# A change to a kernel

A Trainium2 kernel in raw Bass. Each change is traced through the code before it is run; then its result is given, and at the end why.

## The inputs

From the reference program:

~~~python
kernel_name = 'mk_recurrent_d1_jaxref_r8_23be85'
~~~

The reference program's inputs, by name, type and shape:

~~~text
L0_attn_hidden_states: float32 [2, 1024, 512]
L0_attn_w_qkv: float32 [1536, 512]
L0_attn_q_ln_w: float32 [512]
L0_attn_q_ln_b: float32 [512]
L0_attn_k_ln_w: float32 [512]
L0_attn_k_ln_b: float32 [512]
L0_attn_w_out: float32 [512, 512]
L0_ffn_lora_A: float32 [8, 16, 512]
L0_ffn_lora_B: float32 [8, 512, 16]
L0_ffn_W: float32 [512, 512]
L0_ffn_bias: float32 [512]
L0_ffn_lora_weights: float32 [8]
~~~

## The kernel

This version passes the check below. Parts that the changes do not touch are left out, as marked.

~~~python
from contextlib import ExitStack
import concourse.bass as bass
from concourse import mybir
F32 = mybir.dt.float32
F32R = mybir.dt.float32r
BF16 = mybir.dt.bfloat16
ALU = mybir.AluOpType
ACT = mybir.ActivationFunctionType
AX = mybir.AxisListType
P = 128
B, S, D = 2, 1024, 512
H = 32
HD = D // H
DC = D // P
TILES = B * S // P
GT = 4
GROUPS = TILES // GT
SB = S // P
CLIP = 8.0
LN_EPS = 1e-5
NR, LR = 8, 16
LORA_SCALE = 32 / LR
QH = 4
QUADS = B * H // QH
BUFS = 3
PARTS = 3
N_ALIBI = 4 * PARTS
HALF = 64
TERMS = [(0, 0), (0, 1), (1, 0)]
R_DOT = N_ALIBI
R_MAX = R_DOT + len(TERMS) * HD
K_MAX = R_MAX
R_LOW = R_MAX + 2
K_EXP = R_LOW + 1
CW = 512
MASKED = -1e30
# ... lines 37 to 42 left out
def unit_cols(u):
    c, kb = UNITS[u]
    q0 = max(CW * c, P * kb)
    return q0, CW * (c + 1) - q0
# ... lines 47 to 49 left out
def unit_pairs(u):
    return 2 if unit_cols(u)[1] > CW // 2 else 1
# ... lines 52 to 54 left out
    return sum(is_diag(x) for x in range(u))
MAX = [[(0, 0, 0), (0, 4, 1), (1, 0, 0), (1, 4, 1)], [(0, 1, 0), (1, 1, 0)],
       [(0, 2, 0)], [(1, 2, 0)], [(0, 3, 0)], [(1, 3, 0)],
       [(0, 4, 0)], [(1, 4, 0)], [(0, 5, 0)], [(1, 5, 0)], [(0, 5, 1), (1, 5, 1)], [(0, 6, 0)], [(1, 6, 0)],
       [(0, 6, 1)], [(1, 6, 1)], [(0, 7, 0)], [(1, 7, 0)], [(0, 7, 1)], [(1, 7, 1)]]
NMAX, END0, END1 = len(MAX), 5, len(MAX) - 1
def piece_cols(qb, kc):
    return min(CW, P * (qb + 1) - CW * kc)
HEAD = 5
TURN_R, NRED = 19, NMAX + 1
FIRST, LAST = QUADS, 0
def slot_at(r):
    i = HEAD + r - (r > TURN_R)
    return 1 + i // NMAX, i % NMAX
def slot_of_end(end):
    return next(r for r in range(NRED) if r != TURN_R and slot_at(r)[1] == end)
def has_slot(left, r):
# ... lines 72 to 78 stand in the diff
        for n in unit:
            out.append(range(done, done + n))
            done += n
    assert done == NRED
    return out
# ... lines 84 to 91 left out
HEAD_ROWS = 0
# ... lines 93 to 95 left out
RING = 7
def places():
    exp_at, rows_at, red_at, owner, n_exp = {}, {}, {}, {}, 0
    at = 0
    for u in range(NU):
# ... lines 101 to 104 left out
        for j in range(2):
# ... lines 106 to 110 left out
            for r in SPREAD[2 * u + j]:
                red_at[r] = at
                for g in range(2):
                    owner[at] = ("red", 2 * r + g)
                    at += 1
    return exp_at, rows_at, red_at, owner, n_exp
EXP_AT, ROWS_AT, RED_AT, OWNER, FULL_E = places()
PLACES = -(-len(OWNER) // RING) * RING
# ... lines 119 to 121 left out
def has_place(left, at):
    if at not in OWNER:
        return False
    kind, number = OWNER[at]
    if kind == "red":
        return has_slot(left, number // 2)
    if at in ROWS_AT.values():
        return has_rows(left, 0 if ROWS_AT[0] == at else 1)
    return has_unit(left, max(u for (u, j), first in EXP_AT.items() if first <= at))
def count(left, kind, at=PLACES):
    return sum(OWNER[x][0] == kind for x in range(at) if has_place(left, x))
def exp_base(n, left):
    if left == FIRST:
        return HEAD_ROWS
    if left == LAST:
        return HEAD_ROWS + count(FIRST, "exp") + (QUADS - 2) * FULL_E + count(1, "exp") + FULL_E - count(2, "exp")
    return n * FULL_E + HEAD_ROWS + count(FIRST, "exp")
def red_base(n, left):
    if left == FIRST:
        return HEAD
    if left == LAST:
        return HEAD + (QUADS - 1) * NRED + count(1, "red") // 2
    return (n + 1) * NRED + HEAD
# ... lines 145 to 150 left out
assert RED_AT[TURN_R] % RING + 1 < RING
assert count(BUFS, "exp") == FULL_E == count(2, "exp") and count(2, "red") == 2 * NRED
assert all(has_place(FIRST, at) for at in range(PLACES - 2 * RING, PLACES) if at in OWNER)
def build(nc, x_in, w_qkv, q_w, q_b, k_w, k_b, w_out, lora_a, lora_b, ffn_w, ffn_bias, lora_w, alibi, out):
    with ExitStack() as ctx:
        sem = lambda name: ctx.enter_context(nc.semaphore(name))
        sb = lambda name, shape, dt: ctx.enter_context(nc.sbuf_tensor(name, shape, dt))
        scratch = {(t, part): nc.dram_tensor(f"{t}{part + 1}_scratch", [B, D, S], F32R, kind="Internal").ap()
                   for t in "qk" for part in range(2)}
        alibi_r = nc.dram_tensor("alibi_scratch", [2, H, N_ALIBI, S], F32R, kind="Internal").ap()
        psum = ctx.enter_context(nc.psum_tensor("psum", [P, 8, 512], F32))
        bank = [psum[:, i, :] for i in range(8)]
        v_all = sb("v_all", [P, QUADS, SB, QH * HD], F32)
        z_all = sb("z_all", [P, TILES, D], F32)
# ... lines 165 to 177 stand in the diff
        staged = sem("staged")
        av = attn[:, :, :, :].rearrange("p (b m) k f -> p b m k f", b=B)
        def stage(pool, n, i, t):
            pool.tensor_copy(at[t % 2].rearrange("p (m f) -> p m f", f=QH * HD),
                             av[:, bass.ds((i >> 1) % B, 1), :, bass.ds((i % 2) * TB + t, 1), :]
                             .rearrange("p a m k f -> p (a m k) f")).then_inc(staged, 1)
        qT = [qT0] + [sb(f"qT{i}", [P, 2, S], F32R) for i in range(1, BUFS)]
        kT = [kT0] + [sb(f"kT{i}", [P, 2, S], F32R) for i in range(1, BUFS)]
# ... lines 186 to 192 stand in the diff
    FULL0, LO0, STORE0 = 4, 2, 32
    def __init__(self, nc, sem, sb, qk_bank, ident, scratch):
        self.nc, self.qk_bank, self.ident, self.scratch = nc, qk_bank, ident, scratch
        self.qk = [sb(f"qk{i}", [P, 2, 2, D], F32) for i in range(2)]
        self.full = [sb(f"full{i}", [P, 2, 2 * P], F32) for i in range(2)]
# ... lines 198 to 205 left out
    def tensor(self, pe, n, par, k, pair):
        pe.wait_ge(self.qk_norm, (n >> 2) * 2 + 2)
        pe.wait_ge(self.qk_full, 2 * n - 2 + self.FULL0)
        for x in range(2):
            c = 2 * (k % 2) + x
            for t in range(2):
                mm = pe.transpose(self.qk_bank[par][:, (2 * x + t) * P:(2 * x + t + 1) * P],
                                  self.qk[pair][:, k // 2, t, c * P:(c + 1) * P], self.ident[:, :])
        mm.then_inc(self.qk_turned, 1)
    def scalar(self, act, n, par, k, pair):
# ... lines 216 to 225 left out
    def gpsimd(self, pool, n, par, k, pair):
        pool.wait_ge(self.qk_hi, n + 1)
        pool.tensor_tensor(self.part[1][par][:, :, :], self.full[par][:, :, :], self.part[0][par][:, :, :].bitcast(F32),
                           ALU.subtract).then_inc(self.qk_lo, 1)
    def sync(self, sp, n, par, k, pair):
        t, c0 = "qk"[k // 2], 2 * (k % 2)
        row, tok = (n >> 4) % B, (n >> 2) % 4
        for x, (ready, start) in enumerate(((self.qk_hi, 0), (self.qk_lo, self.LO0))):
            sp.wait_ge(ready, n + 1 + start)
            dst = self.scratch[t, x][bass.ds(row, 1), c0 * P:(c0 + 2) * P, bass.ds(tok * 2 * P, 2 * P)].bitcast(F32)
            sp.dma_start(dst.rearrange("a (c p) t -> p (a c) t", p=P), self.part[x][par][:, :, :].bitcast(F32))\
# ... lines 237 to 242 left out
class QuadLoads:
    SEM = 16 * 2 * 2 * (len(TERMS) + 1)
    POSITIONS = 16 * 2 * 2
    def __init__(self, sem, scratch, alibi, alibi_r, ones, low):
        self.scratch, self.alibi, self.alibi_r, self.ones, self.low = scratch, alibi.bitcast(BF16), alibi_r, ones, low
# ... lines 248 to 256 left out
    def load_positions(self, sp, s, q, k):
        for tile, t in ((k, 1), (q, 0)):
            for g in range(2):
                r0 = HALF * g + 1 - t
                sp.dma_start(tile[r0:r0 + N_ALIBI - 1:2, :, :].bitcast(F32),
                             self.alibi_of(t, 1 - t)[0].unsqueeze(1).broadcast_to([N_ALIBI // 2, 2, S])).then_inc(self.loaded[s], 16)
    def load(self, sp, n, s, tile, t):
        for g in range(2):
            r0 = HALF * g + t
            slopes = self.alibi_of(t, t).rearrange("(m p g) r s -> g m r p s", p=2, g=2)[g]
            sp.dma_start(tile[r0:r0 + N_ALIBI - 1:2, :, :].bitcast(F32), slopes[bass.ds(n % (H // QH), 1)]
                         .rearrange("a r p s -> (a r) p s")).then_inc(self.loaded[s], 16)
            for j, term in enumerate(TERMS):
                src = self.scratch["qk"[t], term[t]].bitcast(F32).rearrange("b (m p g d) s -> g (b m) d p s", p=2, g=2, d=HD)[g]
                r1 = HALF * g + R_DOT + HD * j
                sp.dma_start(tile[r1:r1 + HD, :, :].bitcast(F32), src[bass.ds(n, 1)].rearrange("a d p s -> (a d) p s"))\
                  .then_inc(self.loaded[s], 16)
    def low_rows(self, pool):
        for t in range(2):
            for b in range(SB):
# ... lines 277 to 279 left out
    ROWS_SET = 1 + 4 * SB
    ROWS_IN = 16 * 2 * 3
    def load_rows(self, sp, q, k):
        for g in range(2):
            r0 = HALF * g + R_MAX
            sp.dma_start(k[r0:r0 + 2, :, :].bitcast(F32).rearrange("r p (a t) -> r (p a) t", t=P),
                         self.ones[:, :].unsqueeze(1).broadcast_to([2, 2 * SB, P])).then_inc(self.ones_in, 16)
            for tile, t in ((q, 0), (k, 1)):
# ... lines 288 to 294 stand in the diff
        sb = lambda name, shape, dt: ctx.enter_context(nc.sbuf_tensor(name, shape, dt))
        wt_hi = sb("wt_hi", [P, DC, WG * D], F32R)
        wt_lo = sb("wt_lo", [P, DC, WG * D], F32R)
        w_raw = [z_all[:, 2 * GT:3 * GT, :], z_all[:, 3 * GT:4 * GT, :]]
        w_raw += [turner.qk[i][:, :, :, :].rearrange("p a b d -> p (a b) d") for i in range(2)]
# ... lines 300 to 303 left out
        qk, qk_norm = turner.qk, turner.qk_norm
        bias_bc = sb("bias_bc", [P, D], F32)
        la, lbt = z_all[:, GT, :], z_all[:, GT + 1, :]
        lb = z_all[:, GT + 2, :].rearrange("p (t r) -> p t r", t=DC)
        lwb = sb("lwb", [P, NR], F32)
        eps = sb("eps", [P, 1], F32)
        st = sb("st", [P, 3, 6], F32)
# ... lines 311 to 316 stand in the diff
        lora_in = sem("lora_loaded")
        small_in = sem("small_loaded")
        lb_scaled = sem("lora_b_scaled")
        ln_turned = sem("ln_turned")
        ln_scaled = sem("ln_scaled")
# ... lines 322 to 343 left out
        turn_bank = [bank[0], bank[1]]
        out_bank = bank[2:6]
        prep_bank = [bank[6], bank[7]] + out_bank
        xr = x_in.rearrange("b (t p) d -> (b t) p d", p=P)
        w_src = [w_qkv[g * D:(g + 1) * D, :] for g in range(3)] + [ffn_w]
        UP = turner.UP
        LORA, SMALL = 16 * (1 + DC + 1), 16 * 5
        PREP = len(prep_bank)
        vt = v_all[:, :, :, :].rearrange("p (b m) k f -> p b m k f", b=B)
# ... lines 353 to 362 left out
        with nc.Block() as block:
            @block.sync
            def _(sp):
# ... lines 366 to 375 left out
                sp.dma_start(lwb[:, :], lora_w.rearrange("(a n) -> a n", a=1).broadcast_to([P, NR])).then_inc(lora_in, 16)
# ... lines 377 to 380 left out
                sp.dma_start(bias_bc[:, :], ffn_bias.rearrange("(a n) -> a n", a=1).broadcast_to([P, D])).then_inc(small_in, 16)
# ... lines 382 to 385 left out
                def body(g, first, last):
                    for t in range(GT):
# ... lines 388 to 390 left out
                        units(g, t, first, lambda *unit: turner.sync(sp, *unit))
                        if last and t == 1:
                            turner.stored(sp, SB)
                            sp.wait_ge(quad_in.alibi_in, 16)
                            quad_in.load_positions(sp, 0, qT0, kT0)
                            quad_in.load(sp, 0, 0, kT0, 1)
                            quad_in.load(sp, 0, 0, qT0, 0)
                            sp.wait_ge(quad_in.ones_set, quad_in.ROWS_SET)
                            quad_in.load_rows(sp, qT0, kT0)
                groups(sp, body)
            @block.gpsimd
            def _(pool):
                pool.memset(eps[:, :], LN_EPS).then_inc(consts, 1)
                for m, fill in ((ident, 0.0), (mask_q[0], 0.0), (mask_q[1], 0.0)):
                    pool.memset(m[:, :], fill).then_inc(consts, 1)
                for m, fill in zip(mask_k, (MASKED, 0.0)):
                    pool.memset(m[:, :, :], fill).then_inc(consts, 1)
                pool.wait_ge(consts, 6)
                def put(m, row, at, fill):
                    pool.affine_select(out=m, in_=m, compare_op=ALU.not_equal, fill=fill, base=-at,
                                       pattern=[[1, m.shape[1]]], channel_multiplier=-row).then_inc(consts, 1)
                put(ident[:, :], 1, 0, 1.0)
                put(mask_q[0][:, :], 2, 0, 1.0)
                put(mask_q[1][:, :], 2, 0, 1.0)
                for g in range(2):
                    put(mask_k[1][:, g, :], 2, P - P * g + 1, MASKED)
                    pool.affine_select(out=mask_k[0][:, g, :], in_=mask_k[0][:, g, :], compare_op=ALU.is_ge, fill=0.0,
                                       base=P * g - P - 2, pattern=[[1, 2 * P]], channel_multiplier=-2).then_inc(consts, 1)
# ... lines 419 to 424 stand in the diff
                for i in range(2):
                    pool.sem_inc(turner.qk_store[i], turner.STORE0)
                def body(g, first, last):
                    for t in range(GT):
                        units(g, t, first, lambda *unit: turner.gpsimd(pool, *unit))
                groups(pool, body)
            @block.scalar
            def _(act):
                act.sem_inc(turner.qk_full, turner.FULL0)
# ... lines 434 to 453 left out
                def body(g, first, last):
                    for t in range(GT):
# ... lines 456 to 459 left out
                        units(g, t, first, lambda *unit: turner.scalar(act, *unit))
# ... lines 461 to 466 left out
            def _(pe):
                pe.wait_ge(consts, 14)
                def turn_weights(n):
                    g, dc = n // DC, n % DC
# ... lines 471 to 474 left out
                    dst = prep_bank[n % PREP]
                    if g < 3:
                        for t in range(4):
                            mm = pe.transpose(dst[:, t * P:(t + 1) * P], w_raw[g][:, t, dc * P:(dc + 1) * P], ident[:, :])
                    else:
                        pe.wait_ge(lbt_ready, 1)
                        pe.matmul(dst[:, :], la[:, dc * P:(dc + 1) * P], lbt[:, :], start=True, stop=False)
                        for t in range(4):
                            mm = pe.matmul(dst[:, t * P:(t + 1) * P], w_raw[g][:, t, dc * P:(dc + 1) * P], ident[:, :],
                                           start=False, stop=(t == 3))
                    mm.then_inc(w_turned, 1)
                def turn_x(n, t):
                    pe.wait_ge(x_norm, n + 1)
                    for c in range(DC):
                        mm = pe.transpose(turn_bank[t % 2][:, c * P:(c + 1) * P], xt[:, t, c * P:(c + 1) * P], ident[:, :])
                    mm.then_inc(x_turned, 1)
                def project(n, t, which, signal):
                    wcols = slice(which * D, (which + 1) * D)
                    terms = [(xT_hi, wt_hi), (xT_hi, wt_lo), (xT_lo, wt_hi)]
                    for j, (a, w) in enumerate(terms):
                        for c in range(DC):
                            mm = pe.matmul(out_bank[which], a[t % 2][:, c, :], w[:, c, wcols],
                                           start=(j == 0 and c == 0), stop=(j == 2 and c == DC - 1))
                    mm.then_inc(signal, 1)
# ... lines 499 to 501 left out
                for t in range(DC):
                    mm = pe.transpose(turn_bank[1][:, t * P:(t + 1) * P], lb[:, t, :], ident[:, :])
                mm.then_inc(lb_turned, 1)
# ... lines 505 to 511 left out
                pe.transpose(turn_bank[1][:, 0:4 * DC], ln_rows[:, :], ident[0:4 * DC, 0:4 * DC]).then_inc(ln_turned, 1)
# ... lines 513 to 536 left out
            def _(v):
                v.sem_inc(qk_clip, 2)
                v.sem_inc(v_done, 1)
                v.sem_inc(z_done, 1)
                CHAIN = 5
                chained = [0]
                def chain(ins, base):
                    chained[0] += 1
                    ins.then_inc(dve, 1)
                    v.wait_ge(dve, base + chained[0])
                def stats(slot, src, base):
                    chain(v.bn_stats(st[:, slot, :], src), base)
                    v.sem_inc(waited, 1)
                    return v.bn_aggr(mv[:, slot, :], st[:, slot, :])
                def x_stats(t, k, base):
                    v.wait_ge(x_in_sem[t], 16 * k)
                    stats(2, xt[:, t, :], base).then_inc(x_stat, 1)
                def x_normalise(n, t, base):
                    v.wait_ge(x_sd, n + 1)
                    chain(v.reciprocal(rs[:, 2:3], sd[:, 2:3]), base)
                    v.tensor_scalar(xt[:, t, :], xt[:, t, :], mv[:, 2, 0:1], rs[:, 2:3], ALU.subtract, ALU.mult).then_inc(x_norm, 1)
                def x_split(n, par):
                    v.wait_ge(x_hi, n + 1)
                    v.tensor_tensor(xT_lo[par][:, :, :], turn_bank[par][:, :].rearrange("p (c t) -> p c t", c=DC),
                                    xT_hi[par][:, :, :].bitcast(F32), ALU.subtract).then_inc(x_lo, 1)
                def weights_lo(g):
                    for n in range(g * DC, (g + 1) * DC):
                        v.wait_ge(w_hi_done, n + 1)
                        v.tensor_tensor(wt_lo[:, n % DC, g * D:(g + 1) * D], prep_bank[n % PREP][:, :],
                                        wt_hi[:, n % DC, g * D:(g + 1) * D].bitcast(F32), ALU.subtract).then_inc(w_lo_done, 1)
# ... lines 567 to 569 left out
                for t in range(DC):
                    lbv = lb[:, t, :].rearrange("p (n r) -> p n r", n=NR)
                    ins = v.tensor_tensor(lbv, lbv, lwb[:, :].unsqueeze(2).broadcast_to([P, NR, LR]), ALU.mult)
                ins.then_inc(lb_scaled, 1)
# ... lines 574 to 576 left out
                v.tensor_scalar(lbt[:, :], turn_bank[1][:, :], LORA_SCALE, None, ALU.mult).then_inc(lbt_ready, 1)
# ... lines 578 to 581 left out
                for i, scale in enumerate((HD ** -0.5, 1.0)):
                    ins = v.tensor_scalar(turner.ln[:, 2 * i:2 * i + 2, :],
                                          turn_bank[1][:, 2 * i * DC:2 * (i + 1) * DC].rearrange("p (a c) -> p a c", c=DC),
                                          scale, None, ALU.mult)
                ins.then_inc(ln_scaled, 1)
                v.wait_ge(small_in, SMALL)
                before = chained[0]
                def body(g, first, last):
                    for t in range(GT):
                        n = g * GT + t
                        nxt = not (last and t == GT - 1)
                        base = n * CHAIN + before
                        pair = qk[t // 2]
                        chained[0] = 0
                        if nxt:
                            x_stats((t + 1) % GT, g + 1 + (t + 1) // GT, base)
                        for i, ready in ((0, q_out), (1, k_out)):
                            v.wait_ge(ready, n + 1)
                            v.tensor_scalar(pair[:, i, t % 2, :], out_bank[i], -CLIP, CLIP, ALU.max, ALU.min).then_inc(qk_clip, 1)
                            v.wait_ge(qk_clip, 2 * n + i + 3)
                            agg = stats(i, pair[:, i, t % 2, :], base)
                            if i:
                                agg.then_inc(qk_stat, 1)
                            if i == 0 and nxt:
                                x_normalise(n + 1, (t + 1) % GT, base)
                        v.wait_ge(v_out, n + 1)
                        half = g >> 1
                        dst = vt[:, bass.ds(half, 1), :, bass.ds((g % 2) * GT + t, 1), :].rearrange("p a m k f -> p (a m k) f")
                        v.tensor_scalar(dst, out_bank[2].rearrange("p (m f) -> p m f", f=QH * HD), -CLIP, CLIP,
# ... lines 611 to 614 left out
                        chain(v.reciprocal(rs[:, 0:2], sd[:, 0:2]), base)
                        for i in range(2):
                            ins = v.tensor_scalar(pair[:, i, t % 2, :], pair[:, i, t % 2, :], mv[:, i, 0:1], rs[:, i:i + 1],
                                                  ALU.subtract, ALU.mult)
                        ins.then_inc(qk_norm, 1)
                        v.wait_ge(z_out, n + 1)
# ... lines 621 to 627 stand in the diff
        prob = [sb(f"prob{i}", [P, QH, CW], F32) for i in range(NPROB)]
        oT = [sb(f"oT{i}", [P, CW], F32) for i in range(2)]
        top = sb("top", [P, 2, 2, SB + 4], F32)
        top1 = sb("top1", [P, 2, 2, 4], F32)
        mcol = [sb(f"mcol{i}", [P, 2, 2, 2, 4], F32R) for i in range(2)]
        mrow = [sb(f"mrow{i}", [32, P], F32) for i in range(2)]
        inv = sb("inv", [P, 2 * 4, QH], F32)
        warm = sb("warm", [P, 1], F32)
        wo_raw = turner.qk[0][:, :, :, :].rearrange("p a b d -> p (a b) d")
        ring, out_t = bank[0:RING], bank[RING]
        loaded, LOADS, LOADED0 = quad_in.loaded, quad_in.SEM, quad_in.POSITIONS
# ... lines 639 to 641 left out
        red_done = sem("red_done")
        m_joined = sem("m_joined")
        m_high = sem("m_high")
        m_cols = [sem(f"m_cols{c}") for c in range(2)]
        m_in = [sem(f"m_in{c}") for c in range(2)]
        rows_out = sem("rows_out")
# ... lines 648 to 653 stand in the diff
        o_taken = sem("o_taken")
        inv_done = sem("inv_done")
        wo_in = sem("wo_loaded")
        wo_hi_done = sem("wo_hi_done")
        ROWS_SEM = 16 * 4
        ROWS0, PV0 = 64, 16
        turn_after = {0: 0, 1: 1, 2: 2, 3: 3}
        HRING = RING - 1
# ... lines 662 to 672 left out
        def exp_number(n, left, at):
            return exp_base(n, left) + count(left, "exp", at)
        with nc.Block() as block:
            @block.sync
            def _(sp):
                def send_rows(s, c):
                    for g in range(2):
                        for p in range(2):
                            r = HALF * g + R_MAX
                            j = 16 * g + 8 * p
                            sp.dma_start(qT[s][r:r + 2, p, c * CW:(c + 1) * CW].bitcast(F32).rearrange("x (b t) -> x b t", t=P),
                                         mrow[c][j:j + 8, :]).then_inc(m_in[c], 16)
                for k in range(2):
                    turner.sync(sp, *turner.last_pair(k))
                quad_in.load_positions(sp, 1, qT[1], kT[1])
                quad_in.load(sp, 1, 1, kT[1], 1)
                quad_in.load(sp, 1, 1, qT[1], 0)
                for k in range(2, turner.UP):
                    turner.sync(sp, *turner.last_pair(k))
# ... lines 692 to 694 left out
                def step(n, s, i, left):
                    new = (s + 2) % BUFS
                    if 2 <= left < FIRST:
                        sp.wait_ge(exp_done, exp_base(n, left) + 1)
                        sp.sem_inc(seen, 1)
                        quad_in.load(sp, n + 2, new, qT[new], 0)
                    for c in sorted(range(2), key=lambda c: ROWS_U[c]):
# ... lines 702 to 704 left out
                        if left == FIRST and c == 0:
                            for k in range(1, BUFS):
                                quad_in.load_rows(sp, qT[k], kT[k])
                    if left == FIRST:
                        quad_in.load_positions(sp, 2, qT[2], kT[2])
                        turner.stored(sp, TILES)
                        quad_in.load(sp, 2, 2, kT[2], 1)
                    if left == 1:
                        sp.dma_start(wo_raw[:, :, :], w_out.rearrange("(t p) d -> p t d", p=P)).then_inc(wo_in, 16)
                    if BUFS <= left < FIRST:
                        sp.wait_ge(exp_done, exp_number(n, left, EXP_AT[NU1 - 1, unit_pairs(NU1 - 1) - 1]) + 2)
                        sp.sem_inc(seen, 1)
                        quad_in.load(sp, n + BUFS, s, kT[s], 1)
# ... lines 718 to 721 left out
            def _(pool):
                for c in range(2):
                    pool.sem_inc(m_in[c], ROWS0)
                for k in range(2):
                    turner.gpsimd(pool, *turner.last_pair(k))
# ... lines 727 to 729 left out
                def copy_v(n, s):
                    pool.tensor_copy(vq[s][:, :, :, 0:HD], v_all[:, bass.ds(n, 1), :, :]
                                     .rearrange("p a k (h d) -> p (a k) h d", h=QH)).then_inc(v_copied, 1)
                for k in range(2, turner.UP):
                    turner.gpsimd(pool, *turner.last_pair(k))
                def split(c, quad):
                    m = top1[:, :, :, :] if c else top[:, :, :, 0:4]
# ... lines 737 to 739 left out
                    pool.tensor_tensor(lo, m, hi.bitcast(F32), ALU.subtract).then_inc(m_cols[c], 1)
                def splits(n, left, before, after):
                    for r in range(NRED):
                        if r == TURN_R or not has_slot(left, r) or not before <= RED_AT[r] < after:
                            continue
                        quad, k = slot_at(r)
                        if left == LAST or k not in (END0, END1):
# ... lines 747 to 753 stand in the diff
                        split(0 if k == END0 else 1, n + quad)
                def step(n, s, i, left):
                    if left >= 1:
                        if left < FIRST:
                            pool.wait_ge(pv_done, unit_number(n - 2, 0, NU1) + PV0)
                        copy_v(n + 1, (s + 1) % BUFS)
                    done = 0
                    for u in range(NU):
                        if u == NU - 1 or is_diag(u):
                            here = PLACES if u == NU - 1 else EXP_AT[u, unit_pairs(u) - 1]
                            splits(n, left, done, here)
                            done = here
                        if has_unit(left, u) and is_diag(u):
                            pool.wait_ge(exp_done, exp_number(n, left, EXP_AT[u, unit_pairs(u) - 1]) + 2)
                            pool.sem_inc(unit_seen, 1)
# ... lines 769 to 775 stand in the diff
            def _(act):
                def copy_rows(c, number, src):
                    act.wait_ge(rows_out, number + 1)
                    act.activation(mrow[c][:, :], src[0:32, 0:P], ACT.Copy).then_inc(exp_done, 1)
                for k in range(turner.UP):
                    turner.scalar(act, *turner.last_pair(k))
                act.activation(warm[:, :], ident[:, 0:1], ACT.Exp)
                if HEAD_ROWS:
                    copy_rows(0, 0, ring[2 * HEAD % HRING])
# ... lines 785 to 787 left out
                def take_weights(n, left, slots):
                    for r in slots:
                        for x in range(2):
                            if left == LAST and r in WO_SLOTS:
                                act.wait_ge(red_out, red_base(n, left) + r + 1)
                                act.activation(wo_hi[:, 2 * r + x, :], ring[(RED_AT[r] + x) % RING], ACT.Copy).then_inc(wo_hi_done, 1)
                def step(n, s, i, left):
                    for u in range(NU):
                        for c in range(2):
                            if u == ROWS_U[c] and has_rows(left, c):
                                act.wait_ge(m_in[c], (n + ROWS_Q[c]) * ROWS_SEM + ROWS0)
                                copy_rows(c, 2 * n + 2 + HEAD_ROWS + (ROWS_U[c] > ROWS_U[1 - c]), ring[ROWS_AT[c] % RING])
                        if has_unit(left, u):
                            w, np = unit_cols(u)[1], unit_pairs(u)
                            act.wait_ge(pv_done, unit_number(n, left, u) - NPROB + 1 + PV0)
                            for j in range(np):
                                if j == 1:
                                    take_weights(n, left, SPREAD[2 * u])
                                for g in range(2):
                                    src = ring[(EXP_AT[u, j] + g) % RING]
                                    act.wait_ge(exp_out[g], unit_base(n, left) + pairs_before(left, u) + j + 1)
                                    if np == 2:
                                        act.activation(prob[u % NPROB][:, 2 * j + g, 0:w], src[:, 0:w], ACT.Exp).then_inc(exp_done, 1)
                                    else:
                                        act.activation(prob[u % NPROB][:, g:QH:2, 0:w], src[:, 0:2 * w].rearrange("r (p w) -> r p w", p=2),
# ... lines 813 to 820 left out
            def _(pe):
                pe.sem_inc(pv_done, PV0)
                def bank_free(n, left, at):
                    back, of = at - RING, left
                    while True:
                        if back < 0:
                            if of == FIRST:
                                break
                            back, of = back + PLACES, of if of == BUFS else of + 1
                        elif has_place(of, back):
                            break
                        else:
                            back -= RING
                    before = n if of == left and back < at else n - 1
                    if of == FIRST and back < 0:
                        uses = [x for x in range(2 * HEAD + HEAD_ROWS) if x % HRING == at % RING]
                        if at % RING < HRING and uses:
# ... lines 838 to 844 stand in the diff
                    assert before is n or left == BUFS or of == left + 1
                    kind, _ = OWNER[back]
# ... lines 847 to 853 stand in the diff
                    def mask(j, g, dst, cols, start, stop):
                        rows = slice(HALF * g, HALF * (g + 1))
                        src = mask_k[j][rows, g, 2 * P - cols:2 * P]
                        if len(dst.shape) == 3:
                            src = src.unsqueeze(1).broadcast_to([HALF, n, cols])
                        return pe.matmul(dst, mask_q[j][rows, P * g:P * (g + 1)], src, start=start, stop=stop)
                    several = diag and n > 1
                    if several:
                        for j in range(2):
                            for g in range(2):
                                if j == 0:
                                    free(g)
                                mask(j, g, banks[g][:, 0:n * w].rearrange("r (n w) -> r n w", n=n), w, j == 0, False)
                    for x, (p, qb, kc) in enumerate(pieces):
                        for g in range(2):
                            rows = slice(HALF * g, HALF * g + K_MAX)
# ... lines 870 to 880 stand in the diff
                    q0, w = unit_cols(u)
                    np, at = unit_pairs(u), EXP_AT[u, j]
                    for k, p in enumerate([j] if np == 2 else range(2)):
                        for g in range(2):
                            if k == 0:
                                bank_free(n, left, at + g)
                            rows = slice(HALF * g, HALF * g + K_EXP)
                            mm = pe.matmul(ring[(at + g) % RING][:, k * w:(k + 1) * w], kT[s][rows, p, kb * P:(kb + 1) * P],
                                           qT[s][rows, p, q0:q0 + w], start=True, stop=True)
                            if p == 1 or np == 2:
                                mm.then_inc(exp_out[g], 1)
                def apply_v(n, s, left, u):
# ... lines 893 to 901 left out
                    for h in range(QH):
                        mm = pe.matmul(out_t[32 * h:32 * h + 32, q0 - CW * c:q0 - CW * c + w], vq[s][:, kb, h, :],
                                       prob[u % NPROB][:, h, 0:w], start=(u == first), stop=(u == final))
                    mm.then_inc(pv_done, 1)
                def turn_rows(c, q, dst):
                    pe.wait_ge(m_cols[c], q + 1)
                    pe.transpose(dst[0:32, 0:P], mcol[c][:, :, :, :, :].bitcast(F32).rearrange("p g a x b -> p (g a x b)"),
                                 ident[:, :]).then_inc(rows_out, 1)
                def turn_output(n, left):
                    for c in range(2):
                        at = RED_AT[TURN_R] + c
                        bank_free(n, left, at)
                        if left == FIRST:
                            mm = pe.transpose(ring[at % RING][:, 0:P], ident[:, :], ident[:, :])
                            continue
                        pe.wait_ge(o_taken, 2 * n + 1 + c)
                        for b in range(4):
                            mm = pe.transpose(ring[at % RING][:, b * P:(b + 1) * P], oT[c][:, b * P:(b + 1) * P], ident[:, :])
                    mm.then_inc(red_out, 1)
                def turn_out_weights(n, left, r):
                    pe.wait_ge(wo_in, 16)
                    for x in range(2):
                        at = RED_AT[r] + x
                        bank_free(n, left, at)
                        dc = 2 * r + x
                        for t in range(4):
                            mm = pe.transpose(ring[at % RING][:, t * P:(t + 1) * P], wo_raw[:, t, dc * P:(dc + 1) * P], ident[:, :])
                    mm.then_inc(red_out, 1)
                pe.wait_ge(loaded[0], LOADS + LOADED0)
# ... lines 931 to 942 stand in the diff
                        for r in which:
                            if r == TURN_R:
                                turn_output(n, left)
                            elif left == LAST and r in WO_SLOTS:
                                turn_out_weights(n, left, r)
                            elif has_slot(left, r):
# ... lines 949 to 951 left out
                                maxima_slot((s + quad) % BUFS, MAX[k], [ring[(RED_AT[r] + g) % RING] for g in range(2)],
                                            lambda g: bank_free(n, left, RED_AT[r] + g))
                    for u in range(NU):
                        for c in range(2):
                            if u == ROWS_U[c] and has_rows(left, c):
                                bank_free(n, left, ROWS_AT[c])
                                turn_rows(c, n + ROWS_Q[c], ring[ROWS_AT[c] % RING])
# ... lines 959 to 966 left out
                        slots(SPREAD[2 * u])
# ... lines 968 to 975 left out
                        slots(SPREAD[2 * u + 1])
                    if left == FIRST:
                        pe.wait_ge(quad_in.ones_in, quad_in.ROWS_IN * BUFS)
                steps(pe, step)
            @block.vector
            def _(v):
# ... lines 982 to 1001 stand in the diff
                def normalise(n, slot, at):
                    v.wait_ge(red_out, slot + 1)
                    o = psum[:, at % RING:at % RING + 2, :].rearrange("p c (b h x) -> p (c b) h x", b=4, h=QH)
                    v.reciprocal(inv[:, :, :], o[:, :, :, HD]).then_inc(inv_done, 1)
                    v.wait_ge(inv_done, n + 1)
# ... lines 1007 to 1012 stand in the diff
                        v.wait_ge(m_joined, quad)
                    maxima(slot, at, MAX[k])
                    if k == END1:
                        join(quad, slot + 1)
                for r in range(HEAD):
                    reduce(r, 2 * r % HRING, 0, r)
                def step(n, s, i, left):
                    for r in range(NRED):
                        if not has_slot(left, r):
                            continue
                        slot = red_base(n, left) + count(left, "red", RED_AT[r]) // 2
# ... lines 1024 to 1038 stand in the diff
                steps(v, step)
def combine_stage(nc, sem, bank, x_in, wo_hi, wo_lo, z_all, at, staged, stage, ident, out):
    with ExitStack() as ctx:
        sb = lambda name, shape, dt: ctx.enter_context(nc.sbuf_tensor(name, shape, dt))
        aT_hi = [sb(f"aT_hi{i}", [P, DC, P], F32R) for i in range(2)]
# ... lines 1044 to 1049 left out
        turn_bank, out_bank = [bank[0], bank[1]], [bank[2], bank[3]]
# ... lines 1051 to 1069 left out
        with nc.Block() as block:
# ... lines 1071 to 1105 left out
            def _(pe):
                pe.sem_inc(a_turned, A0)
                def turn_tile(n, t):
                    pe.wait_ge(staged, n + 1)
                    for c in range(DC):
                        mm = pe.transpose(turn_bank[t % 2][:, c * P:(c + 1) * P], at[t % 2][:, c * P:(c + 1) * P], ident[:, :])
                    mm.then_inc(a_turned, 1)
                turn_tile(0, 0)
                def step(n, i, t, left):
# ... lines 1115 to 1119 left out
                    for j, (a, w) in enumerate([(aT_hi, wo_hi), (aT_hi, wo_lo), (aT_lo, wo_hi)]):
                        for c in range(DC):
                            mm = pe.matmul(out_bank[t % 2][:, :], a[t % 2][:, c, :], w[:, c, :],
                                           start=(j == 0 and c == 0), stop=(j == 2 and c == DC - 1))
                    mm.then_inc(projected, 1)
                tiles(pe, step)
            @block.vector
            def _(v):
                v.sem_inc(multiplied, MUL0)
                v.sem_inc(y_done, Y0)
                for t in range(2):
                    v.sem_inc(y_stored[t], 16)
                def cut(n, t):
                    v.wait_ge(a_hi, n + 1)
                    v.tensor_tensor(aT_lo[t % 2][:, :, :], turn_bank[t % 2][:, :].rearrange("p (c t) -> p c t", c=DC),
                                    aT_hi[t % 2][:, :, :].bitcast(F32), ALU.subtract).then_inc(a_lo, 1)
                cut(0, 0)
                def step(n, i, t, left):
# ... lines 1138 to 1141 left out
                    v.tensor_tensor(prod[t % 2][:, :], out_bank[t % 2][:, :], gate[t % 2][:, :], ALU.mult).then_inc(multiplied, 1)
# ... lines 1143 to 1145 left out
                    v.tensor_tensor(y[t % 2][:, :], prod[t % 2][:, :], xc[t % 2][:, :], ALU.add).then_inc(y_done, 1)
# ... lines 1147 to 1149 left out
def alibi_rows():
# ... lines 1151 to 1154 left out
    rows = _np.empty((2, H, N_ALIBI, S), _np.float32)
    for h in range(H):
        left = _np.float32(slopes[h])
# ... lines 1158 to 1165 left out
def kernel(**inputs):
# ... lines 1167 to 1176 left out
    rows = alibi_rows()
# ... lines 1178 to 1183 left out
~~~

## The check

Each version is built for the chip and then run in the instruction-level simulator with its race detector on. The run must end, and the outputs must be finite and agree with the reference within bounds. A version can fail by a data race, a semaphore race, a deadlock, NaN or inf, wrong values, a read of memory that it has not written, or a refusal by the build. The simulator fills memory that was never written with NaN and refuses most reads of bytes that still belong to an earlier tile.

## Change 1, to the kernel above

~~~diff
--- before.py
+++ after.py
@@ -72,7 +72,7 @@
     return r == TURN_R or slot_at(r)[0] <= left or left == LAST and r in WO_SLOTS
 def has_unit(left, u):
     return left < FIRST if u < NU1 else left >= 1
-SLOTS = [(1, 1), (0, 1), (1, 1), (0, 1), (1, 1), (0, 2), (1, 1), (0, 2), (0, 1), (2, 0), (2, 0), (1, 0)]
+SLOTS = [(1, 1), (0, 1), (1, 1), (0, 1), (1, 1), (0, 3), (0, 1), (1, 1), (0, 2), (1, 0), (2, 0), (1, 0)]
 def spread():
     out, done = [], 0
     for unit in SLOTS:
@@ -165,13 +165,14 @@
         ident = sb("ident", [P, P], F32)
         mask_q = [sb(f"mask_q{i}", [P, 2 * P], BF16) for i in range(2)]
         mask_k = [sb(f"mask_k{i}", [P, 2, 2 * P], BF16) for i in range(2)]
+        causal = sb("causal", [P, CW], F32)
         qT0 = sb("qT0", [P, 2, S], F32R)
         kT0 = sb("kT0", [P, 2, S], F32R)
         ones = sb("ones", [2, P], F32)
         low = [sb(f"low_{t}", [1, S], F32) for t in "qk"]
         turner = Turner(nc, sem, sb, [bank[6], bank[7]], ident, scratch)
         quad_in = QuadLoads(sem, scratch, alibi, alibi_r, ones, low)
-        project_stage(nc, sem, bank, turner, quad_in, v_all, z_all, ident, mask_q, mask_k, qT0, kT0, ones,
+        project_stage(nc, sem, bank, turner, quad_in, v_all, z_all, ident, mask_q, mask_k, causal, qT0, kT0, ones,
                       x_in, w_qkv, q_w, q_b, k_w, k_b, lora_a, lora_b, ffn_w, ffn_bias, lora_w)
         attn = v_all
         at = [turner.full[i][:, :, :].rearrange("p a t -> p (a t)") for i in range(2)]
@@ -186,7 +187,7 @@
         assert (QUADS - 1) % BUFS == 0
         wo_hi = kT[1][:, :, :].rearrange("p a (b d) -> p (a b) d", d=D)
         wo_lo = qT[1][:, :, :].rearrange("p a (b d) -> p (a b) d", d=D)
-        attend_stage(nc, sem, psum, bank, turner, quad_in, qT, kT, v_all, ident, mask_q, mask_k, attn, w_out, wo_hi, wo_lo, stage)
+        attend_stage(nc, sem, psum, bank, turner, quad_in, qT, kT, v_all, ident, mask_q, mask_k, causal, attn, w_out, wo_hi, wo_lo, stage)
         combine_stage(nc, sem, bank, x_in, wo_hi, wo_lo, z_all, at, staged, stage, ident, out)
 class Turner:
     UP = 4
@@ -288,7 +289,7 @@
                 r1 = HALF * g + R_LOW
                 sp.dma_start(tile[r1:r1 + 1, :, :].bitcast(F32), self.low[t][:, :].unsqueeze(1).broadcast_to([1, 2, S]))\
                     .then_inc(self.ones_in, 16)
-def project_stage(nc, sem, bank, turner, quad_in, v_all, z_all, ident, mask_q, mask_k, qT0, kT0, ones,
+def project_stage(nc, sem, bank, turner, quad_in, v_all, z_all, ident, mask_q, mask_k, causal, qT0, kT0, ones,
                   x_in, w_qkv, q_w, q_b, k_w, k_b, lora_a, lora_b, ffn_w, ffn_bias, lora_w):
     WG = 4
     with ExitStack() as ctx:
@@ -311,6 +312,7 @@
         mv = sb("mv", [P, 3, 2], F32)
         sd = sb("sd", [P, 3], F32)
         rs = sb("rs", [P, 3], F32)
+        causal_set = sem("causal_set")
         consts = sem("consts")
         x_in_sem = [sem(f"x_loaded{i}") for i in range(GT)]
         w_in_sem = [sem(f"w_loaded{i}") for i in range(WG)]
@@ -419,6 +421,10 @@
                 pool.wait_ge(consts, 13)
                 put(mask_q[0][:, :], 2, 1, 1.0)
                 quad_in.convert_alibi(pool)
+                pool.memset(causal[:, :], 0.0).then_inc(causal_set, 1)
+                pool.wait_ge(causal_set, 1)
+                pool.affine_select(out=causal[:, :], in_=causal[:, :], compare_op=ALU.is_ge, fill=MASKED, base=CW - P,
+                                   pattern=[[-1, CW]], channel_multiplier=1).then_inc(causal_set, 1)
                 pool.memset(ones[:, :], -1.0).then_inc(quad_in.ones_set, 1)
                 quad_in.low_rows(pool)
                 pool.sem_inc(turner.qk_lo, turner.LO0)
@@ -621,7 +627,7 @@
                         v.tensor_tensor(z_all[:, bass.ds(n, 1), :].rearrange("p a d -> p (a d)"), out_bank[3], bias_bc[:, :],
                                         ALU.add).then_inc(z_done, 1)
                 groups(v, body)
-def attend_stage(nc, sem, psum, bank, turner, quad_in, qT, kT, v_all, ident, mask_q, mask_k, attn, w_out, wo_hi, wo_lo, stage):
+def attend_stage(nc, sem, psum, bank, turner, quad_in, qT, kT, v_all, ident, mask_q, mask_k, causal, attn, w_out, wo_hi, wo_lo, stage):
     with ExitStack() as ctx:
         sb = lambda name, shape, dt: ctx.enter_context(nc.sbuf_tensor(name, shape, dt))
         vq = [sb(f"vq{i}", [P, SB, QH, 32], F32) for i in range(BUFS)]
@@ -648,6 +654,7 @@
         exp_out = [sem(f"exp_out{g}") for g in range(2)]
         exp_done = sem("exp_done")
         unit_seen = sem("unit_seen")
+        slot_seen = sem("slot_seen")
         seen = sem("step_seen")
         masked = sem("masked")
         pv_done = sem("pv_done")
@@ -747,7 +754,7 @@
                             continue
                         slot = red_base(n, left) + count(left, "red", RED_AT[r]) // 2
                         if k == END0:
-                            pool.wait_ge(red_done, slot + 1)
+                            pool.wait_ge(red_done, 2 * slot + 2)
                         else:
                             pool.wait_ge(m_joined, n + quad + 1)
                         pool.sem_inc(unit_seen, 1)
@@ -769,7 +776,7 @@
                             pool.affine_select(out=prob[u % NPROB][:, :, 0:P], in_=prob[u % NPROB][:, :, 0:P], compare_op=ALU.is_ge,
                                                fill=0.0, base=0, pattern=[[0, QH], [1, P]], channel_multiplier=-1).then_inc(masked, 1)
                     if left == LAST:
-                        pool.wait_ge(red_done, red_base(n, left) + count(left, "red") // 2)
+                        pool.wait_ge(red_done, 2 * red_base(n, left) + count(left, "red"))
                         stage(pool, 0, 0, 0)
                 steps(pool, step)
             @block.scalar
@@ -838,7 +845,7 @@
                             if uses[-1] == 2 * HEAD:
                                 pe.wait_ge(exp_done, 1)
                             else:
-                                pe.wait_ge(red_done, uses[-1] // 2 + 1)
+                                pe.wait_ge(red_done, uses[-1] + 1)
                         if at % RING == HRING:
                             pe.wait_ge(turner.qk_full, turner.UP * TILES + turner.FULL0)
                         return
@@ -847,7 +854,7 @@
                     if kind == "exp":
                         pe.wait_ge(exp_done, exp_base(before, of) + count(of, "exp", back) + 1)
                     else:
-                        pe.wait_ge(red_done, red_base(before, of) + count(of, "red", back) // 2 + 1)
+                        pe.wait_ge(red_done, 2 * red_base(before, of) + count(of, "red", back) + 1)
                 def maxima_slot(s, pieces, banks, free):
                     qb, kc = pieces[0][1:]
                     w, n, diag = piece_cols(qb, kc), len(pieces), kc == qb // 4
@@ -870,11 +877,7 @@
                             if not several:
                                 free(g)
                             mm = pe.matmul(banks[g][:, x * w:(x + 1) * w], qT[s][rows, p, qb * P:(qb + 1) * P],
-                                           kT[s][rows, p, kc * CW:kc * CW + w], start=not several, stop=not diag or several and x == n - 1)
-                    if diag and not several:
-                        for j in range(2):
-                            for g in range(2):
-                                mm = mask(j, g, banks[g][:, w - P:w], P, False, j == 1)
+                                           kT[s][rows, p, kc * CW:kc * CW + w], start=not several, stop=x == n - 1)
                     mm.then_inc(red_out, 1)
                 def exponents(n, s, left, u, j):
                     c, kb = UNITS[u]
@@ -931,12 +934,12 @@
                 for r in range(HEAD):
                     def head_free(g):
                         if 2 * r + g >= HRING:
-                            pe.wait_ge(red_done, r - HRING // 2 + 1)
+                            pe.wait_ge(red_done, 2 * r + g - HRING + 1)
                     maxima_slot(0, MAX[r], [ring[(2 * r + g) % HRING] for g in range(2)], head_free)
                     if r in turn_after:
                         turner.tensor(pe, *turner.last_pair(turn_after[r]))
                 if HEAD_ROWS:
-                    pe.wait_ge(red_done, HEAD - HRING // 2 + 1)
+                    pe.wait_ge(red_done, 2 * HEAD - HRING + 1)
                     turn_rows(0, 0, ring[2 * HEAD % HRING])
                 def step(n, s, i, left):
                     def slots(which):
@@ -982,20 +985,25 @@
                 def maxima(slot, at, pieces):
                     p, qb, kc = pieces[0]
                     w, n, e = piece_cols(qb, kc), len(pieces), SB * kc + qb - 4 * kc
-                    pair = at % RING + 1 < RING and n < 4
                     v.wait_ge(red_out, slot + 1)
-                    for g in [slice(0, 2)] if pair else [slice(g, g + 1) for g in range(2)]:
-                        src = psum[:, (at + g.start) % RING:(at + g.start) % RING + g.stop - g.start, 0:n * w]
+                    diag = n == 1 and kc == qb // 4
+                    if diag:
+                        v.sem_inc(slot_seen, 1)
+                    for g in range(2):
+                        src = psum[:, (at + g) % RING, 0:n * w]
+                        if diag:
+                            v.tensor_tensor_reduce(src, src, causal[:, CW - w:CW], 1.0, MASKED, ALU.add, ALU.max,
+                                                   top[:, g, p, e:e + 1]).then_inc(red_done, 1)
+                            continue
                         if n == 1:
-                            dst = top[:, g, p, e]
+                            dst = top[:, g, p, e:e + 1]
                         elif n == 2:
-                            dst, src = top[:, g, :, e], src.rearrange("r g (p w) -> r g p w", p=2)
+                            dst, src = top[:, g, :, e], src.rearrange("r (p w) -> r p w", p=2)
                         else:
-                            dst, src = top[:, g.start, :, 0:SB + 1:SB], src.rearrange("r g (p e w) -> r (g p) e w", p=2, e=2)
-                        ins = v.tensor_reduce(dst, src, AX.X, ALU.max)
-                    ins.then_inc(red_done, 1)
+                            dst, src = top[:, g, :, 0:SB + 1:SB], src.rearrange("r (p e w) -> r p e w", p=2, e=2)
+                        v.tensor_reduce(dst, src, AX.X, ALU.max).then_inc(red_done, 1)
                 def join(quad, slots):
-                    v.wait_ge(red_done, slots)
+                    v.wait_ge(red_done, 2 * slots)
                     if not isinstance(quad, int) or quad:
                         v.wait_ge(m_cols[1], quad)
                     v.tensor_tensor(top1[:, :, :, :], top[:, :, :, 4:8], top[:, :, :, 8:12], ALU.max).then_inc(m_joined, 1)
@@ -1007,6 +1015,7 @@
                     dst = attn[:, bass.ds(n, 1), :, :].rearrange("p a b (h d) -> p (a b) h d", h=QH)
                     v.tensor_tensor(dst, o[:, :, :, 0:HD], inv[:, :, :].unsqueeze(3).broadcast_to([P, SB, QH, HD]),
                                     ALU.mult).then_inc(red_done, 1)
+                    v.sem_inc(red_done, 1)
                 def reduce(slot, at, quad, k):
                     if k == 0 and (not isinstance(quad, int) or quad):
                         v.wait_ge(m_cols[0], quad)
@@ -1024,15 +1033,15 @@
                         if r == TURN_R:
                             if left == FIRST:
                                 v.wait_ge(red_out, slot + 1)
-                                v.memset(inv[:, :, :], 0.0).then_inc(red_done, 1)
+                                for c in range(2):
+                                    v.memset(inv[:, 4 * c:4 * c + 4, :], 0.0).then_inc(red_done, 1)
                             else:
                                 normalise(n, slot, RED_AT[r])
                         elif left == LAST:
                             for x in range(2):
                                 dc = 2 * r + x
                                 v.wait_ge(wo_hi_done, dc + 1)
-                                ins = v.tensor_tensor(wo_lo[:, dc, :], ring[(RED_AT[r] + x) % RING], wo_hi[:, dc, :].bitcast(F32), ALU.subtract)
-                            ins.then_inc(red_done, 1)
+                                v.tensor_tensor(wo_lo[:, dc, :], ring[(RED_AT[r] + x) % RING], wo_hi[:, dc, :].bitcast(F32), ALU.subtract).then_inc(red_done, 1)
                         else:
                             quad, k = slot_at(r)
                             reduce(slot, RED_AT[r], n + quad, k)
~~~

### Trace

1. The hunks in order.
   - `SLOTS` moves slots among units.
   - `causal` [128,512] F32 is allocated and passed to both stages.
   - `causal_set` is added; GpSimd fills `causal` by memset and affine_select.
   - `slot_seen` is added.
   - Waits on `red_done` are doubled in GpSimd, or become counts per bank in PE.
   - `maxima_slot` loses the mask matmuls for single diagonal pieces.
   - `maxima` works one bank at a time; diagonal pieces use `tensor_tensor_reduce` in place in PSUM.
   - `join` waits for `2 * slots`.
   - `normalise` adds `v.sem_inc(red_done, 1)`.
   - The first TURN_R slot uses two memsets, and the last weights signal once per bank.

2. Does the slot table still close? The running sums per unit are 2, 3, 5, 6, 8, 11, 12, 14, 16, 17, 19, 20, which equals NRED = 20. END0 = 5 falls at r = 0 (i = 5) and END1 = 18 at r = 13. Old r = 13 was second in unit 7, since the old sum was 12 after unit 6. The new sum is also 12 after unit 6, so it stays there. r = 14 (quad 2, k = 0) stays in unit 8. TURN_R = 19 stays in unit 11, j = 0, after the same total of other slots, so `RED_AT[TURN_R] % RING + 1 < RING` keeps its value unless a hidden row place depends on SLOTS. The rows constants are left out.

3. Is the new mask the same triangle? `base=CW - P`, step -1 and multiplier 1 keep zero where column <= 384 + p. The slice `causal[:, CW-w:CW]` turns this into local column <= w - 128 + p. For qb = 5, kc = 1, w = 256: key 512 + col <= 640 + p gives col <= 128 + p, the same. For qb = 3, w = 512, col <= 384 + p. For qb = 2, w = 384, col <= 256 + p. The value -1e30 is finite.

4. Which pieces lose the matmul mask? Only n == 1 with kc == qb // 4. Vector uses the same test, so each is masked once. The slots with n = 2 and 4 remain `several`, with mask matmuls starting the bank and `stop=x == n - 1` ending it. A non-diagonal n = 1 piece has start True and stop True.

5. Operands. The tensor inputs are one PSUM source and one SBUF source, and the PSUM output is F32, which the Trainium skill's PSUM page allows for VectorE. `src` and the causal slice are both [128, w]. The accumulator output `top[:, g, p, e:e+1]` is [128,1]. The builder's argument order for this call is not printed. n = 2 gives dst [128,2] from [128,2,128] or [128,2,256]. n = 4 gives [128,2,2] from [128,2,2,128], at e = 0 and 8.

6. Who writes `causal` before its read? GpSimd memsets, waits `causal_set >= 1`, then selects; the read is in a later Block. `consts` is untouched, so `wait_ge(consts, 14)` keeps its count. The extra space is 2 KiB per partition. Hidden values such as NPROB prevent a total.

7. Head counts. For r = 3, g = 0, index 6 reuses bank 0 and waits 6 - 6 + 1 = 1, which is the reduce of index 0. For r = 4, g = 1, index 9 waits 4, index 3's reduce. In the first step `uses[-1] + 1` names the last head user of the bank, at most 10. These are right.

8. Steady counts. `red_base` counts slots, so place `back` has completed at `2 * red_base + count(of, "red", back) + 1`: the first bank of slot S at 2S+1, the second at 2S+2. A GpSimd split waits 2S+2, and `join` waits `2 * (slot+1)`, the same. The final stage waits `2 * red_base + count`. All need every slot to add exactly 2, in bank order. Maxima adds one per g, each after its own read. The last weights add one per x, and Vector's read of bank x follows `wo_hi_done`, so ACT is finished there too. The two memsets add one each.

9. TURN_R after the first step. The Vector lines are the tensor_tensor that reads both banks, `.then_inc(red_done, 1)`, then `v.sem_inc(red_done, 1)`. The total is 2. Are the two ordered so that 2S+1 means the read is finished? The first increment fires on completion of the multiply. The second is a stand-alone semaphore instruction. The Trainium skill's PSUM page says a sequencer instruction waits only for earlier ones to be dispatched, so its increment can fire while the engine instruction is still in flight. No wait on the multiply stands between them.

10. Does any wait use 2S+1? Units of width 512 or 384 have two pairs: 2 in c = 0, 6 in c = 1, so 16 pairs; the other four units have one each, 20 pairs in all and 40 places. With 40 red places and, if the rows take one place each, 2 more, there are 82 places and PLACES = 84. If unit 11 has one pair and rows fall earlier, TURN_R holds places 80 and 81, banks 3 and 4. In the next step place 3 has back = -4 + 84 = 80. `bank_free` then waits `red_done >= 2S + 1`, and PE writes bank 3. Whatever the exact places, the first TURN bank's successor waits for an odd value.

11. Values for a middle step. Before the multiply `red_done` is 2S. If the stand-alone increment lands first, it becomes 2S+1 with the multiply still reading `o`, and PE's wait opens. In the intended order the multiply brings 2S+1. So one wait can be met by either of two increments that nothing orders, and the early one lets a matmul write a bank that Vector reads. The old code had one completion increment there and waited for it, so the fault is new.

12. Do the other bare increments share this? `v.sem_inc(slot_seen, 1)` feeds no printed wait. `v.sem_inc(qk_clip, 2)` and `pe.sem_inc(pv_done, PV0)` stand at the start, before any work they could overtake. Only the one in `normalise` stands for unfinished work.

13. Same-engine hazards in the new reduce. `top` is read by `join` behind `2 * slots` and by the GpSimd split behind 2S+2; `top1` is read by the split behind `m_joined`. PE rewrites each bank only after that bank's increment. Bank g + 1 differs from the bank just freed, so no collision follows. These close.

14. Weighing. The mask, counts and slot table hold. The riskiest line is the bare `sem_inc(red_done, 1)` behind the multiply: its order against the multiply's completion rests on nothing printed, and PE waits on the odd value. The forecast is a semaphore race, met at the first non-first TURN_R slot. A pass remains possible if the simulator orders that increment behind the multiply; space and the builder's signature are smaller unknowns.

Verdict before the run: it fails with a semaphore race (chance of passing: 45 in 100).

### Result

The version failed with a semaphore race.

~~~text
SemaphoreRace: PE (I-5146) waits for semaphore $154 red_done >= 89, which can be met by DVE (I-8495) (incremented it to 88), DVE (I-7221) (incremented it to 89) and also by DVE (I-8495) (incremented it to 88), DVE (I-7228) (incremented it to 90): on hardware the wait may pass after either.
~~~

## Trying a fix

Steps 9 to 11 found it. With n = 0, TURN_R is slot 44: slot 43 leaves `red_done` at 88, the multiply (I-7221) should bring 89, and the bare `v.sem_inc(red_done, 1)` (likely I-7228) brings 90. PE's wait for 89 accepts either; each bank needs its own completion increment.

~~~diff
--- before.py
+++ after.py
@@ -1013,8 +1013,9 @@
                     v.reciprocal(inv[:, :, :], o[:, :, :, HD]).then_inc(inv_done, 1)
                     v.wait_ge(inv_done, n + 1)
-                    dst = attn[:, bass.ds(n, 1), :, :].rearrange("p a b (h d) -> p (a b) h d", h=QH)
-                    v.tensor_tensor(dst, o[:, :, :, 0:HD], inv[:, :, :].unsqueeze(3).broadcast_to([P, SB, QH, HD]),
-                                    ALU.mult).then_inc(red_done, 1)
-                    v.sem_inc(red_done, 1)
+                    for c in range(2):
+                        dst = attn[:, bass.ds(n, 1), 4 * c:4 * c + 4, :].rearrange("p a b (h d) -> p (a b) h d", h=QH)
+                        v.tensor_tensor(dst, o[:, 4 * c:4 * c + 4, :, 0:HD],
+                                        inv[:, 4 * c:4 * c + 4, :].unsqueeze(3).broadcast_to([P, 4, QH, HD]),
+                                        ALU.mult).then_inc(red_done, 1)
                 def reduce(slot, at, quad, k):
                     if k == 0 and (not isinstance(quad, int) or quad):
~~~

Each half multiply reads one bank and signals on its own completion, the form the reduces and the two memsets already use without complaint up to 89. The slot still adds 2, so no wait changes, and no space is added. The slices cover all eight blocks once, and the reciprocal is still awaited. The risk is a fault in later steps or in the last slots, which the run had not reached; a pass is likely. Chance of passing: 85 in 100.

The patched version passed the check.

The pass confirms that giving each half of the multiply its own completion increment removes the race on `red_done`, and that the steps after the failing wait and the last slots hold too; the patched version was not run on a chip. It cures the fault and keeps the count per bank, with a second multiply in place of the bare increment in every step but the first. The printed code shows no other bare increment on `red_done`.

## Why change 1 failed

The deciding rule is in the message: a wait must not be open to either of two increments that nothing orders. By the Trainium skill's PSUM page an increment attached to an engine instruction fires on its completion, while a sequencer instruction waits only for earlier work to be dispatched. Before the change the slot had one increment, on the multiply that read both banks, and PE waited for that.

A chip could be harmed too: PE may write a bank during Vector's read, which the same page calls a collision with wrong data. That outcome is not run.

The trace in hindsight. The forecast was right. Steps 9 to 11 decided it: two increments for one multiply, the second bare, and an odd wait between them. The count can be redone without any place number: ten head increments, 40 from the first step, 38 from the 19 slots before TURN_R in the second and one from the multiply give 89.

Step 5 is false in "from [128,2,128] or [128,2,256]": both slots with n = 2 have w = `piece_cols` = 256, so the source is [128,2,256] each time.

Step 10's place numbers rest on left-out lines of `places()`, and step 2's remark on row places does too; the finding did not need either. The result settles step 14's doubt about how the simulator orders the bare increment. The kernel was built and the patched version passed, so space and the argument order of `tensor_tensor_reduce` were no obstacle.

To carry over. When a semaphore changes from one count per slot to one per bank, check that each new count is attached to the instruction that finishes with that bank or to a later compute instruction of its engine, or stands behind an explicit drain of that engine or a wait for that instruction's completion. A bare `sem_inc` added to make up the total, with no such wait or drain in front of it, does not mark completion, and a wait for the value between the two can be met by either unless the bare increment is ordered after that wait.
